# A change to a kernel

A Trainium2 kernel in raw Bass. Each change is traced through the code before it is run; then its result is given, and at the end why.

## The inputs

From the reference program:

~~~python
kernel_name = 'mk_prb_d2_jaxref_r8_6c0ae0'
~~~

The reference program's inputs, by name, type and shape:

~~~text
L0_attn_hidden_states: float32 [1, 2048, 256]
L0_attn_Wq: float32 [256, 256]
L0_attn_bq: float32 [256]
L0_attn_Wk: float32 [256, 256]
L0_attn_bk: float32 [256]
L0_attn_Wv: float32 [256, 256]
L0_attn_bv: float32 [256]
L0_attn_Wo: float32 [256, 256]
L0_attn_bo: float32 [256]
L0_ffn_router_gate: float32 [8, 256]
L0_ffn_expert_gate_up: float32 [8, 256, 256]
L0_ffn_expert_down: float32 [8, 128, 256]
L1_attn_Wq: float32 [256, 256]
L1_attn_bq: float32 [256]
L1_attn_Wk: float32 [256, 256]
L1_attn_bk: float32 [256]
L1_attn_Wv: float32 [256, 256]
L1_attn_bv: float32 [256]
L1_attn_Wg: float32 [256, 256]
L1_attn_bg: float32 [256]
L1_ffn_Wr: float32 [256, 1]
L1_ffn_br: float32 [1]
L1_ffn_W1: float32 [256, 1024]
L1_ffn_b1: float32 [1024]
L1_ffn_W2: float32 [1024, 256]
L1_ffn_b2: float32 [256]
~~~

## The kernel

This version passes the check below. Parts that the changes do not touch are left out, as marked.

~~~python
from contextlib import ExitStack
import numpy as np
import concourse.bass as bass
from concourse import mybir
F32 = mybir.dt.float32
BF16 = mybir.dt.bfloat16
ALU = mybir.AluOpType
ACT = mybir.ActivationFunctionType
AX = mybir.AxisListType
P = 128
T, E = 2048, 256
NT = T // P
BLK = 512
NB = T // BLK
TPB = BLK // P
KH = E // P
NH, HD = 16, 16
HG = 4
NG = NH // HG
QROWS = [0, 0, 1, 1, 0, 2]
KROWS = [0, 1, 0, 1, 2, 0]
CROWS = 16 * len(QROWS)
MROWS = 3
NEX, INTER = 8, 128
SLOTS = 256
DFF = 1024
FC = DFF // P
EPS = 1e-5
SCALE = 1.0 / HD ** 0.5
NIT = NG * NB
TWO_ONES = float(np.array([0x3F803F80], np.uint32).view(np.float32)[0])
GMASK = NIT - NB
NUNIT = NEX * NB
ROWS_BEFORE = [max(0, NG * HG * NB * NB * (u - 8) // (NUNIT - 8)) for u in range(NUNIT + 1)]
TURN_AT = {next(u for u in range(NUNIT) if ROWS_BEFORE[u] >= 64 * (L + 1)): L for L in range(NB - 1)}
RING = [n % 3 for n in range(63)] + [1]
BEFORE = [max([m for m in range(-64, n) if RING[m % 64] == RING[n]]) for n in range(64)]
S1_BANKS = (3, 6, 7)
PLAIN = HG * (NG - 1)
OUT_AT = (11, 13, 14, 15)
QRING = 8
def program(nc, x, wqk, bqk, cosT, sinT, wvr, bv, bo, wgu, wdn, wo, w4, b4, wrb, br, w1, b1, w2, b2, out):
    parts_d = nc.dram_tensor("parts_scratch", [3, NH, 2 * 8, 2, T], BF16).ap()
    den_d = nc.dram_tensor("den_scratch", [NIT, P, HG * BLK // P], F32).ap()
    max_d = nc.dram_tensor("max_scratch", [NIT, 3 * HG * TPB, P], BF16).ap()
    with ExitStack() as ctx:
        def sb(name, shape, dt=F32):
            return ctx.enter_context(nc.sbuf_tensor(name, shape, dt))
        def sem(name):
            return ctx.enter_context(nc.semaphore(name))
        ps = ctx.enter_context(nc.psum_tensor("ps", [P, 8, BLK], F32))
        xs = sb("xs", [P, NT, E])
        wide = sb("wide", [P, NG * T])
        kbig = sb("kbig", [P, NG * HG * T], BF16)
        qring = sb("qring", [P, QRING * HG * BLK], BF16)
        vall = sb("vall", [P, NT * NH * (HD + 1)])
        vst = sb("vst", [P, NT, HG, 32])
        prob = sb("prob", [P, 2, HG * BLK])
# ... lines 59 to 71 left out
        dcol = sb("dcol", [P, 2, HG * BLK // P])
        mneg = sb("mneg", [P, HG * TPB])
        mres = sb("mres", [P, HG * TPB])
        mpad = sb("mpad", [P, P], BF16)
        mt = sb("mt", [3 * HG * TPB, P], BF16)
        lg = sb("lg", [P, NT, NEX])
        rt = sb("rt", [P, 4, NT, NEX])
        rs = sb("rs", [P, 4, NT])
        wtok = sb("wtok", [P, NEX, NT])
        mpart = mpad[:, 0:3 * HG * TPB].rearrange("p (s n) -> p s n", s=3)
        xn = wide[:, 0:NT * E].rearrange("p (t e) -> p t e", t=NT)
        xnT = wide[:, NT * E:2 * NT * E].rearrange("p (k t) -> p k t", k=KH)
        outT = wide[:, :].rearrange("p (g t) -> p g t", g=NG)
        K = kbig[:, :].rearrange("p (c t) -> p c t", t=T)
        kf = kbig[:, HG * T:].bitcast(F32)
# ... lines 87 to 96 left out
        wvr_s = pf[:, 1024:1024 + KH * 264].rearrange("p (k n) -> p k n", k=KH)
        bv_s = pf[:, 1600:1856]
        bo_s = pf[:, 1856:2112]
        cmp = pf[:, 2112:2112 + NEX * NT * NEX].rearrange("p (a t e) -> p a t e", a=NEX, t=NT)
        moe = sb("moe", [P, 2, 768])
        wgu_s = [moe[:, j, 0:512].rearrange("p (k n) -> p k n", k=KH) for j in range(2)]
        wdn_s = [moe[:, j, 512:768] for j in range(2)]
        sg = [vst[:, 4 * j:4 * j + 4, :, :].rearrange("p a b c -> p (a b c)") for j in range(2)]
        hb = [vst[:, 8 + 4 * j:12 + 4 * j, :, :].rearrange("p a b c -> p (a b c)") for j in range(2)]
        dsc = [pf[:, 2048 * j:2048 * j + 1024].rearrange("p (a n) -> p a n", a=TPB) for j in range(2)]
        x_ld = [sem(f"x_ld{c}") for c in range(NB)]
        wqk_ld, tab_ld, wv_ld, wo_ld, w4_ld, wf_ld = (sem(n) for n in ("wqk_ld", "tab_ld", "wv_ld", "wo_ld", "w4_ld", "wf_ld"))
        ids, consts = sem("ids"), sem("consts")
        dve_s, act_s, pool_s = sem("dve_s"), sem("act_s"), sem("pool_s")
        var_ok, std_ok, xn_ok = sem("var_ok"), sem("std_ok"), sem("xn_ok")
        tr_done, xT_a, xT_v = sem("tr_done"), sem("xT_a"), sem("xT_v")
        qk_done, qk_ok = sem("qk_done"), sem("qk_ok")
        v_done, v_ok = sem("v_done"), sem("v_ok")
        rope_p, rope_in_free = sem("rope_p"), sem("rope_in_free")
        r_ok, rem_ok, hi_ok, mid_ok, lo_ok = (sem(n) for n in ("r_ok", "rem_ok", "hi_ok", "mid_ok", "lo_ok"))
        part_st = [sem("part_st0"), sem("part_st1")]
        lgx_ok, ex_ok, wt_ok = sem("lgx_ok"), sem("ex_ok"), sem("wt_ok")
        k_ld = [sem(f"k_ld{g}") for g in range(NG)]
        ones_ok = sem("ones_ok")
        q_ld = sem("q_ld")
        we_ld = [sem("we_ld0"), sem("we_ld1")]
        gu_done, silu_ok, h_ok, dn_done, dsc_ok, acc_ok = (sem(n) for n in ("gu_done", "silu_ok", "h_ok", "dn_done", "dsc_ok", "acc_ok"))
        s1_done, s1_read = sem("s1_done"), sem("s1_read")
        m_chain, mp_ok, mT_done, mt_ok, md_st, m_ld = (sem(n) for n in ("m_chain", "mp_ok", "mT_done", "mt_ok", "md_st", "m_ld"))
        st_done, exp_ok, pv_done, vst_ok = sem("st_done"), sem("exp_ok"), sem("pv_done"), sem("vst_ok")
# ... lines 127 to 133 left out
        w2_s = kbf[:, 4096:6144].rearrange("p (c n) -> p c n", c=FC)
        wo_s = kbf[:, 6144:7168].rearrange("p (g n) -> p g n", g=NG)
        wrb_s = kbf[:, 7168:7424].rearrange("p (k n) -> p k n", k=KH)
        b4_s = kbf[:, 7424:7432]
# ... lines 138 to 147 left out
        rT = wide[:, 2 * T:4 * T].rearrange("p (k t) -> p k t", k=KH)
        hT = vall[:, 0:2048].rearrange("p (c j) -> p c j", c=FC)
        fxT = vall[:, 2048:2560].rearrange("p (k j) -> p k j", k=KH)
        y = vall[:, 2560:3072].rearrange("p (k e) -> p k e", k=2)
# ... lines 152 to 172 left out
        def load_second(sp):
            sp.dma_start(wo_s, wo.rearrange("g p n -> p g n")).then_inc(wo_ld, 16)
            sp.dma_start(wrb_s, wrb.rearrange("(k p) n -> p k n", p=P)).then_inc(w4_ld, 16)
            sp.dma_start(b4_s, b4).then_inc(w4_ld, 16)
            sp.dma_start(br_s, br.partition_broadcast(P)).then_inc(w4_ld, 16)
            sp.dma_start(w4_s, w4.rearrange("(k p) n -> p k n", p=P)).then_inc(w4_ld, 16)
            sp.dma_start(w1_s, w1.rearrange("(k p) n -> p k n", p=P)).then_inc(wf_ld, 16)
            sp.dma_start(w2_s, w2.rearrange("(c p) n -> p c n", p=P)).then_inc(wf_ld, 16)
            sp.dma_start(b1_s, b1).then_inc(wf_ld, 16)
            sp.dma_start(b2_s, b2.partition_broadcast(P)).then_inc(wf_ld, 16)
        def tail_sp(sp):
            for c in range(NB):
                sp.wait_ge(y_ok, TPB * (c + 1))
                sp.dma_start(out[BLK * c:BLK * (c + 1), :].rearrange("(t p) e -> p t e", p=P),
                             xs[:, TPB * c:TPB * (c + 1), :]).then_inc(out_st, 16)
            sp.wait_ge(out_st, 16 * NB)
        def tail_pool(pool):
# ... lines 190 to 196 left out
            for i in range(NT):
                pool.wait_ge(xn_ok, NT + i + 1)
                pool.tensor_tensor(xs[:, i, :], xs[:, i, :], xn2[:, i, :], ALU.add).then_inc(xadd_ok, 1)
            def gate(w):
                b, h = divmod(w, KH)
                pool.wait_ge(dv_ok, w + 1)
                pool.wait_ge(ka_ok, 2 * w + 2)
                pool.tensor_tensor(rT[:, h, BLK * b:BLK * (b + 1)], tq_s[w % 2], gs_s[w % 2], ALU.mult).then_inc(rT_ok, 1)
            pool.wait_ge(lc_ok, 1)
            pool.wait_ge(lr_ok, NB)
# ... lines 207 to 212 left out
            gate(5)
            pool.tensor_tensor(eq, eq, mask.unsqueeze(1).to_broadcast([P, NT, P]), ALU.mult).then_inc(tie_ok, 1)
            gate(6)
            gate(7)
        def tail_pe(pe, project_out):
            def turn(c):
                pe.wait_ge(xn_ok, NT + TPB * (c + 1))
                if c >= 2:
                    pe.wait_ge(xT2_a, c - 1)
                    pe.wait_ge(xT2_v, c - 1)
                for h in range(KH):
                    for j in range(TPB):
                        mm = pe.transpose(ps[:, 2 * (c % 2) + h, P * j:P * (j + 1)],
                                          xn2[:, TPB * c + j, P * h:P * (h + 1)], ident[:, :])
                    mm.then_inc(tr2_done, 1)
# ... lines 228 to 275 left out
            def turn_sel(n):
                k, c = divmod(n, NB)
                if n == 1:
                    pe.wait_ge(w_ok, 1)
                if n >= 2:
                    pe.wait_ge(sT_ok, n - 1)
                for i in range(TPB):
                    mm = pe.transpose(ps[:, 6 + n % 2, P * i:P * (i + 1)], sel[:, TPB * c + i, P * k:P * (k + 1)], ident[:, :])
                mm.then_inc(sT_done, 1)
# ... lines 285 to 308 left out
        def tail_act(act):
# ... lines 310 to 329 left out
            for k in range(KH):
                act.wait_ge(fx_done, k + 1)
                act.activation(fxT[:, k, :], ps[:, k, 0:SLOTS], ACT.Copy).then_inc(fx_ok, 1)
            def take_sel(n):
                k, c = divmod(n, NB)
                act.wait_ge(sT_done, n + 1)
                act.activation(selT[:, k, BLK * c:BLK * (c + 1)], ps[:, 6 + n % 2, :], ACT.Copy).then_inc(sT_ok, 1)
            take_sel(0)
            act.wait_ge(wf_ld, 64)
# ... lines 339 to 343 left out
        def take_turned(act, c):
            act.wait_ge(tr2_done, 2 * c + 1)
            act.activation(xnT2[:, 0, BLK * c:BLK * (c + 1)], ps[:, 2 * (c % 2), :], ACT.Copy).then_inc(xT2_a, 1)
        def tail_dve(dve):
            n_rank = [0]
            def link(ins):
                n_rank[0] += 1
                ins.then_inc(rank_s, 1)
                dve.wait_ge(rank_s, n_rank[0])
            def norm2(c):
                dve.wait_ge(std_ok, NB + 1)
                link(dve.reciprocal(rstd[:, TPB * c:TPB * (c + 1)], std[:, TPB * c:TPB * (c + 1)]))
                for i in range(TPB * c, TPB * (c + 1)):
                    dve.tensor_scalar(xn2[:, i, :], xs[:, i, :], mv[:, i, 0:1], rstd[:, i:i + 1],
                                      ALU.subtract, ALU.mult).then_inc(xn_ok, 1)
            def turned(c):
                dve.wait_ge(tr2_done, 2 * c + 2)
                dve.tensor_copy(xnT2[:, 1, BLK * c:BLK * (c + 1)], ps[:, 1 + 2 * (c % 2), :]).then_inc(xT2_v, 1)
# ... lines 362 to 373 left out
            dve.wait_ge(lc_ok, 1)
            dve.tensor_scalar(gm[:, 1:2], gm[:, 0:1], -1.0, None, ALU.mult).then_inc(gm_ok, 1)
            dve.wait_ge(tconst, 4)
            dve.wait_ge(wo_done, NT)
            dve.memset(cnt[:, 1, 0:1], 0.0)
            def rank(i):
                l = lcol[:, i:i + 1]
                link(dve.tensor_scalar(junk[:, P * i:T], lrow[:, P * i:T], l, 0.0, ALU.is_gt, ALU.add, accum_out=cnt[:, 0, i:i + 1]))
                if i:
                    link(dve.tensor_scalar(junk[:, 0:P * i], lrow[:, 0:P * i], l, 0.0, ALU.is_ge, ALU.add, accum_out=cnt[:, 1, i:i + 1]))
            for w in range(NB * KH):
# ... lines 385 to 394 left out
                dve.scalar_tensor_tensor(out=tq_s[w % 2], in0=ps[:, 4 * (w % 2) + 3, :], scalar=b4_s[:, 6 + h:7 + h], in1=st_s[h][b % 2],
                                         op0=ALU.add, op1=ALU.mult).then_inc(dv_ok, 1)
                rank(2 * w)
                rank(2 * w + 1)
# ... lines 399 to 405 left out
            for n in range(8):
                dve.wait_ge(rt_done, n + 1)
                xc = xs[:, 2 * n:2 * n + 2, :]
                dve.tensor_tensor(xc, ps[:, 6 + n % 2, :].rearrange("p (t e) -> p t e", t=2), xc, ALU.add).then_inc(rt_add, 1)
            dve.wait_ge(ew_ok, 1)
            dve.scalar_tensor_tensor(out=ew[:, 1, :], in0=cnt[:, 3, :], scalar=SLOTS - 0.5, in1=ew[:, 0, :],
                                     op0=ALU.is_lt, op1=ALU.mult).then_inc(em_ok, 1)
            dve.wait_ge(z_done, 1)
            link(dve.tensor_reduce(gm[:, 2:3], ps[:, 7, 0:NT], AX.X, ALU.add))
            link(dve.reciprocal(gm[:, 3:4], gm[:, 2:3]))
            dve.tensor_scalar(ew[:, 2, :], ew[:, 1, :], gm[:, 3:4], None, ALU.mult).then_inc(w_ok, 1)
            dve.wait_ge(wf_ld, 64)
            for k in range(2):
                dve.wait_ge(y1_done, k + 1)
                dve.tensor_tensor(y[:, k, :], ps[:, k, 0:E], b2_s, ALU.add).then_inc(y1_ok, 1)
            dve.wait_ge(rt_add, 8)
            dve.wait_ge(w_ok, 1)
            for i in range(NT):
                dve.wait_ge(sc_done, i + 1)
                dve.scalar_tensor_tensor(out=xs[:, i, :], in0=ps[:, 2 + i % 4, 0:E], scalar=ew[:, 2, i:i + 1], in1=xs[:, i, :],
                                         op0=ALU.mult, op1=ALU.add).then_inc(y_ok, 1)
        mturn = ps[:, 5, 0:P // 2].bitcast(BF16)
        mbank = mturn[0:3 * HG * TPB, :]
        block = ctx.enter_context(nc.Block())
        def chain(eng, s, start=0):
            n = [start]
            def link(ins):
                n[0] += 1
                ins.then_inc(s, 1)
                eng.wait_ge(s, n[0])
            return link
        def is_first(it):
            return isinstance(it, int) and it == 0
        def q_slot(it, rows, h, off, n):
            return qring[0:rows, bass.ds((it & (QRING - 1)) * (HG * BLK) + (h * BLK + off), n)]
        def k_part(it, rows, h, off, n):
            return kbig[0:rows, bass.ds((it & GMASK) * T + (h * T + off), n)]
        @block.sync
        def _(sp):
# ... lines 445 to 449 left out
            def load_expert(e, j, free=None):
                if free is not None:
                    sp.wait_ge(dn_done, free)
                sp.dma_start(wgu_s[j], wgu[bass.ds(e, 1), :, :].rearrange("a (k p) n -> p (a k) n", p=P)).then_inc(we_ld[j], 16)
                sp.dma_start(wdn_s[j], wdn[bass.ds(e, 1), :, :].rearrange("a p n -> p (a n)")).then_inc(we_ld[j], 16)
# ... lines 455 to 463 left out
            def operand_rows(w, part, head, col, n):
                return parts_d[part, head:head + HG, :, w, col:col + n].rearrange("h r n -> r h n")
            def load_k(g):
                for r, part in enumerate(KROWS):
                    sp.dma_start(K[16 * r:16 * r + 16, HG * g:HG * (g + 1), :],
                                 operand_rows(1, part, HG * g, 0, T)).then_inc(k_ld[g], 16)
            def load_q(L, free=None):
                slot, head, col = (L & (QRING - 1)) * (HG * BLK), L & GMASK, (L & 3) * BLK
                if free is not None:
                    sp.wait_ge(st_done, free)
                for r, part in enumerate(QROWS):
                    dst = qring[16 * r:16 * r + 16, bass.ds(slot, HG * BLK)]
                    sp.dma_start(dst.rearrange("p (h n) -> p h n", h=HG),
                                 operand_rows(0, part, head, col, BLK)).then_inc(q_ld, 16)
            load_k(0)
            for L in range(QRING):
                load_q(L)
                sp.wait_ge(q_ld, 96 * (L + 1))
            for g in range(1, NG):
                load_k(g)
            def store_max(L):
                dst = qring[CROWS:CROWS + MROWS, bass.ds((L & (QRING - 1)) * (HG * BLK), HG * BLK)]
                sp.wait_ge(mt_ok, L + 1)
                sp.dma_start(max_d[bass.ds(L, 1), :, :].rearrange("a r p -> (a r) p"), mt[:, :]).then_inc(md_st, 16)
                sp.wait_ge(md_st, L * 16 + 16)
                sp.dma_start(dst, max_d[bass.ds(L, 1), :, :].rearrange("a (s r) p -> (a s) (r p)", s=3)).then_inc(m_ld, 16)
            for u in range(NUNIT):
                if u in TURN_AT:
                    store_max(TURN_AT[u])
                    sp.wait_ge(m_ld, 16 * (TURN_AT[u] + 1))
                if u % NB == 0 and 0 < u // NB < NEX - 1:
                    load_expert(u // NB + 1, (u // NB + 1) % 2, free=TPB * u)
            store_max(NB - 1)
            sp.wait_ge(m_ld, 16 * NB)
            for it in range(1, NIT):
                sp.wait_ge(o_ok, it)
                sp.dma_start(dcol[:, 0, :], osb[HD:P:32, :].rearrange("h (a n) -> h a n", a=P // HG)).then_inc(dn_ld, 16)
                if it <= NIT - QRING:
                    sp.wait_ge(q_ld, 96 * (it + 7))
                    load_q(it + 7, free=it * 64)
                if it == 9:
                    load_second(sp)
# ... lines 506 to 518 left out
        def _(pool):
# ... lines 520 to 527 left out
            pool.affine_select(out=selb[:, :].rearrange("p (g j) -> p g j", g=HG),
                               in_=selb[:, :].rearrange("p (g j) -> p g j", g=HG), compare_op=ALU.not_equal, fill=1.0,
                               base=-HD, pattern=[[-32, HG], [0, 32]], channel_multiplier=1).then_inc(consts, 1)
            vv = vall[:, :].rearrange("p (c d) -> p c d", d=HD + 1)
            pool.memset(vv[:, :, HD:HD + 1], 1.0).then_inc(consts, 1)
            for b in range(NB):
                pool.wait_ge(qk_ok, 4 * (b + 1))
# ... lines 535 to 537 left out
                c = cos_s[:, BLK * b:BLK * (b + 1)]
                s = sin_s[:, BLK * b:BLK * (b + 1)]
                pool.tensor_tensor(tmp[:, 2, :, :], qk[:, b % 2, 2:4, :], c.unsqueeze(1).to_broadcast([P, 2, BLK]), ALU.mult).then_inc(rope_p, 1)
                pool.tensor_tensor(tmp[:, 3, :, :], qk[:, b % 2, 0:2, :], s.unsqueeze(1).to_broadcast([P, 2, BLK]), ALU.mult).then_inc(rope_p, 1)
            pool.wait_ge(xn_ok, NT)
            pool.wait_ge(wv_ld, 48)
            for c in range(NB):
                xc = xs[:, TPB * c:TPB * (c + 1), :]
                pool.tensor_tensor(xc, xc, bo_s.unsqueeze(1).to_broadcast([P, TPB, E]), ALU.add).then_inc(acc_ok, 1)
            pool.wait_ge(lo_ok, NB)
            pool.wait_ge(acc_ok, NB)
            pool.memset(kbig[CROWS:P, :].bitcast(F32), TWO_ONES).then_inc(ones_ok, 1)
            pool.wait_ge(ones_ok, 1)
            with pool.Fori(0, NEX // 2) as pr:
                for k in range(8):
                    b = k % NB
                    pool.wait_ge(dsc_ok, pr * 8 + k + 1)
                    pool.wait_ge(acc_ok, pr * 8 + k + 1)
                    xc = xs[:, TPB * b:TPB * (b + 1), :]
                    pool.tensor_tensor(xc, xc, dsc[k % 2], ALU.add).then_inc(acc_ok, 1)
            v4 = vall[:, :].rearrange("p (t n) -> p t n", t=NT)
            pool.wait_ge(dn_done, 4 * 4 * NEX)
            pool.wait_ge(v_ok, NT)
            pool.memset(vst[:, :, :, :], 0.0).then_inc(nrm_ok, 1)
            pool.wait_ge(nrm_ok, 1)
            def stage_v(it, kt):
                src = v4[:, kt, bass.ds((it & GMASK) * (HD + 1), HG * (HD + 1))]
                pool.tensor_copy(vst[:, kt, :, 0:HD + 1], src.rearrange("p (h d) -> p h d", h=HG)).then_inc(vst_ok, 1)
            for kt in range(NT):
                stage_v(0, kt)
            def normalise(it):
                if isinstance(it, int) and it == NIT - 1:
                    pool.wait_ge(den_ok, 4)
                else:
                    pool.wait_ge(den_ld, it * 64 + 64)
                pool.tensor_tensor(wide[:, bass.ds((it & GMASK) * (T // HG) + (it & 3) * BLK, BLK)], osb[:, :], den[:, :],
                                   ALU.mult).then_inc(nrm_ok, 1)
            for kt in range(NT):
                pool.wait_ge(pv_done, kt + 1)
# ... lines 577 to 587 left out
        def _(pe):
# ... lines 589 to 596 left out
            for n in range(4 * NB):
# ... lines 598 to 606 left out
                mm.then_inc(qk_done, 1)
            pe.wait_ge(wv_ld, 48)
            for i in range(NT):
                if i < 8:
                    pe.wait_ge(qk_ok, i + 9)
                else:
                    pe.wait_ge(v_ok, i - 7)
                for h in range(KH):
                    mm = pe.matmul(ps[:, i % 8, 0:E + NEX], xnT[:, h, P * i:P * (i + 1)], wvr_s[:, h, :],
                                   start=(h == 0), stop=(h == KH - 1))
                mm.then_inc(v_done, 1)
            def pass1(it, kt, kb):
                h, i = divmod(kt, TPB)
                n = 4 * kt + kb
                pe.wait_ge(s1_read, 256 + 2 if is_first(it) and BEFORE[n] < 0 else it * 64 + (256 + 2 + BEFORE[n] + 1))
                pe.matmul(ps[:, S1_BANKS[RING[n]], :], q_slot(it + 4, CROWS, h, P * i, P), k_part(it + 4, CROWS, h, BLK * kb, BLK),
                          start=True, stop=True).then_inc(s1_done, 1)
            def expert_down(k, j, i):
                pe.matmul(ps[:, 4 + i // 2, E * (i % 2):E * (i % 2 + 1)], hb[k % 2][:, P * i:P * (i + 1)], wdn_s[j],
                          start=True, stop=True).then_inc(dn_done, 1)
            def await_down(u):
                pe.wait_ge(h_ok, u + 3)
                pe.wait_ge(acc_ok, u + 4)
            def row_scores(c):
                L, h, i, kb = c // 64, c // 16 % HG, c // 4 % TPB, c % NB
                if c == 0:
                    pe.wait_ge(k_ld[0], 96)
                if c % 64 == 0:
                    pe.wait_ge(q_ld, 96 * (L + 1))
                pe.wait_ge(s1_read, c + 1)
                pe.matmul(ps[:, 6 + c % 2, :], q_slot(L, CROWS, h, P * i, P), k_part(0, CROWS, h, BLK * kb, BLK),
                          start=True, stop=True).then_inc(s1_done, 1)
            def max_transpose(L):
                pe.wait_ge(mp_ok, L + 1)
                pe.transpose(mturn, mpad[:, :], identb[:, :]).then_inc(mT_done, 1)
            pe.wait_ge(v_ok, NT)
            for u in range(NUNIT + 1):
                k = u % 8
                j, b = divmod(k, NB)
                if u < NUNIT:
                    c0, n = ROWS_BEFORE[u], ROWS_BEFORE[u + 1] - ROWS_BEFORE[u]
                    if b == 0:
                        pe.wait_ge(we_ld[j], u // 8 * 32 + 32)
                    pe.wait_ge(h_ok, u + 1)
                for step in range(8):
                    if step < 4 and u < NUNIT:
                        w, h = divmod(step, KH)
                        mm = pe.matmul(ps[:, 2 * (k % 2) + w, :], wgu_s[j][:, h, P * w:P * (w + 1)],
                                       xnT[:, h, BLK * b:BLK * (b + 1)], start=(h == 0), stop=(h == KH - 1))
                        if h == KH - 1:
                            mm.then_inc(gu_done, 1)
                        if step == 1 and u in TURN_AT:
                            pe.wait_ge(acc_ok, u + 3)
                            max_transpose(TURN_AT[u])
                    if step >= 4 and u:
                        if step == 4:
                            await_down(u - 1)
                            if u in TURN_AT:
                                pe.wait_ge(mt_ok, TURN_AT[u] + 1)
                        expert_down((u - 1) % 8, (u - 1) // NB % 2, step - 4)
                    if u < NUNIT:
                        for c in range(c0 + step * n // 8, c0 + (step + 1) * n // 8):
                            row_scores(c)
            pe.wait_ge(dsc_ok, 4 * NEX)
            def before_plain(it, n):
                return {4: 3, 5: 1, 6: 2, 7: None}.get(n, n - 4) if it == PLAIN else n - 4
            def scores(it, kt, h):
                n = 4 * kt + h
                if n == 0:
                    pe.wait_ge(m_ld, it * 16 + 16)
                    pe.wait_ge(q_ld, it * 96 + 96)
                before, bank = BEFORE[n], RING[n]
                if isinstance(it, int) and 64 * it + n >= 64 * PLAIN + 4:
                    before, bank = before_plain(it, n), n % 4
                if before is not None and (not is_first(it) or before >= 0):
                    pe.wait_ge(exp_ok, it * 64 + (before + 1))
                pe.matmul(ps[:, bank, :], k_part(it, CROWS + MROWS, h, P * kt, P),
                          q_slot(it, CROWS + MROWS, h, 0, BLK), start=True, stop=True).then_inc(st_done, 1)
            def values(it, kt):
                pe.wait_ge(exp_ok, it * 64 + (4 * kt + 4))
                pe.wait_ge(vst_ok, it * 16 + (kt + 1))
                if kt == 0 and not is_first(it):
                    pe.wait_ge(o_ok, it)
                for h in range(HG):
                    mm = pe.matmul(ps[32 * h:32 * h + 32, 4, :], vst[:, kt, h, :], prob[:, kt % 2, BLK * h:BLK * (h + 1)],
                                   start=(kt == 0), stop=(kt == NT - 1))
                mm.then_inc(pv_done, 1)
            def spread_den(it):
                pe.wait_ge(o_ok, it + 1)
                pe.wait_ge(mt_ok, NIT)
                pe.matmul(ps[:, 5, :], selb[:, :], osb[:, :], start=True, stop=True).then_inc(lb_done, 1)
            def project_out(i):
                pe.wait_ge(nrm_ok, 14 + i // TPB)
                if i >= 2:
                    pe.wait_ge(wo_read, i - 1)
                for g in range(NG):
                    mm = pe.matmul(ps[:, 6 + i % 2, 0:E], outT[:, g, P * i:P * (i + 1)], wo_s[:, g, :],
                                   start=(g == 0), stop=(g == NG - 1))
                mm.then_inc(wo_done, 1)
# ... lines 706 to 735 left out
            with pe.Fori(1, 12) as it:
                iteration(it, False, True, False, True)
            pe.wait_ge(s1_read, 64 * 16 + 2)
            iteration(12, False, False, False, True)
            pe.wait_ge(wo_ld, 16)
# ... lines 741 to 745 left out
        def _(act):
            act.dma_start(wqk_s, wqk.rearrange("(k p) n -> p k n", p=P)).then_inc(wqk_ld, 16)
            act.dma_start(bqk_s[:, :], bqk).then_inc(wqk_ld, 16)
            act.dma_start(wvr_s, wvr.rearrange("(k p) n -> p k n", p=P)).then_inc(wv_ld, 16)
            act.dma_start(bv_s, bv.partition_broadcast(P)).then_inc(wv_ld, 16)
            act.dma_start(bo_s, bo.partition_broadcast(P)).then_inc(wv_ld, 16)
            for c in range(NB):
                act.wait_ge(var_ok, c + 1)
                act.activation(std[:, TPB * c:TPB * (c + 1)], mv[:, TPB * c:TPB * (c + 1), 1], ACT.Sqrt,
                               bias=epsc[:, :]).then_inc(std_ok, 1)
            for c in range(NB):
                act.wait_ge(tr_done, 2 * c + 1)
                act.activation(xnT[:, 0, BLK * c:BLK * (c + 1)], ps[:, 2 * c, :], ACT.Copy).then_inc(xT_a, 1)
            def high(b):
                act.wait_ge(r_ok, 2 * b + 2)
                if b >= 2:
                    act.wait_ge(part_st[b % 2], 48)
                act.activation(prt[:, b % 2, 0, :, :], rotb[:, b % 2, :, :], ACT.Copy).then_inc(hi_ok, 1)
            def middle(b):
                act.wait_ge(rem_ok, b + 1)
                act.activation(prt[:, b % 2, 1, :, :], rem[:, :, :], ACT.Copy).then_inc(mid_ok, 1)
            act.wait_ge(wqk_ld, 32)
            for b in range(NB + 1):
                for a in range(4 if b < NB else 0):
                    n = 4 * b + a
                    act.wait_ge(qk_done, n + 1)
                    if b >= 2:
                        act.wait_ge(r_ok, 2 * b - 2)
                    act.activation(qk[:, b % 2, a, :], ps[:, n % 8, :], ACT.Identity, bias=bqk_s[:, a:a + 1]).then_inc(qk_ok, 1)
                if b:
                    high(b - 1)
                    middle(b - 1)
            act.wait_ge(lgx_ok, 1)
            act.activation(rt[:, 1, :, :], rt[:, 0, :, :], ACT.Exp).then_inc(ex_ok, 1)
            def silu(u, k):
                act.wait_ge(gu_done, u * 2 + 1)
                act.wait_ge(h_ok, u + 1)
                act.activation(sg[k % 2], ps[:, 2 * (k % 2), :], ACT.Silu).then_inc(silu_ok, 1)
            def scaled(u, k, e):
                act.wait_ge(acc_ok, u + 3)
                for i in range(TPB):
                    if i % 2 == 0:
                        act.wait_ge(dn_done, u * 4 + (i + 2))
                    t = TPB * (k % NB) + i
                    ins = act.activation(dsc[k % 2][:, i, :], ps[:, 4 + i // 2, E * (i % 2):E * (i % 2 + 1)], ACT.Copy,
                                         scale=wtok[:, e:e + 1, t] if isinstance(e, int) else wtok[:, bass.ds(e, 1), t])
                ins.then_inc(dsc_ok, 1)
            act.wait_ge(wt_ok, 1)
            def units(pr, n):
                for k in range(8):
                    if k < n:
                        silu(pr * 8 + (k + 1), (k + 1) % 8)
                    scaled(pr * 8 + k, k, pr * 2 + k // NB)
            silu(0, 0)
            with act.Fori(0, NEX // 2 - 1) as pr:
                units(pr, 8)
            units(NEX // 2 - 1, 7)
            def exps(it, kt, h, plain):
                n = 4 * kt + h
                bank = n % 4 if plain and not (isinstance(it, int) and n < 4) else RING[n]
                act.wait_ge(st_done, it * 64 + (n + 1))
                if h == 0 and (not is_first(it) or kt >= 2):
                    act.wait_ge(pv_done, it * 16 + (kt - 1))
                act.activation(prob[:, kt % 2, BLK * h:BLK * (h + 1)], ps[:, bank, :], ACT.Exp, scale=SCALE).then_inc(exp_ok, 1)
            def take_sums(it):
                act.wait_ge(pv_done, it * 16 + 16)
                act.wait_ge(nrm_ok, it + 1)
                act.activation(osb[:, :], ps[:, 4, :], ACT.Copy).then_inc(o_ok, 1)
            act.wait_ge(acc_ok, 4 * NEX + 4)
            def iteration(it, plain=False):
                for kt in range(NT):
                    for h in range(HG):
                        exps(it, kt, h, plain)
                        if kt == 0 and h == 1 and not is_first(it):
                            take_sums(it - 1)
# ... lines 821 to 823 left out
            iteration(PLAIN, True)
            with act.Fori(PLAIN + 1, NIT) as it:
                iteration(it, True)
            take_sums(NIT - 1)
            tail_act(act)
        @block.vector
        def _(dve):
            link = chain(dve, dve_s)
            dve.memset(mpad[:, :], 0.0)
            link(dve.memset(epsc[:, :], EPS))
            def stats1(c):
                dve.wait_ge(x_ld[c], 16)
                for i in range(TPB * c, TPB * (c + 1)):
                    ins = dve.bn_stats(stats[:, i, :], xs[:, i, :])
                link(ins)
                for i in range(TPB * c, TPB * (c + 1)):
                    ins = dve.bn_aggr(mv[:, i, :], stats[:, i, :])
                ins.then_inc(var_ok, 1)
            def norm1(c):
                dve.wait_ge(std_ok, c + 1)
                link(dve.reciprocal(rstd[:, TPB * c:TPB * (c + 1)], std[:, TPB * c:TPB * (c + 1)]))
                for i in range(TPB * c, TPB * (c + 1)):
                    dve.tensor_scalar(xn[:, i, :], xs[:, i, :], mv[:, i, 0:1], rstd[:, i:i + 1],
                                      ALU.subtract, ALU.mult).then_inc(xn_ok, 1)
            stats1(0)
            for c in range(1, NB):
# ... lines 850 to 855 left out
            def rotate(b):
                dve.wait_ge(qk_ok, 4 * (b + 1))
                dve.wait_ge(tab_ld, 32)
                if b:
                    dve.wait_ge(r_ok, 2 * b)
                c = cos_s[:, BLK * b:BLK * (b + 1)].unsqueeze(1).to_broadcast([P, 2, BLK])
                s = sin_s[:, BLK * b:BLK * (b + 1)].unsqueeze(1).to_broadcast([P, 2, BLK])
                dve.tensor_tensor(tmp[:, 0, :, :], qk[:, b % 2, 0:2, :], c, ALU.mult)
                link(dve.tensor_tensor(tmp[:, 1, :, :], qk[:, b % 2, 2:4, :], s, ALU.mult))
                dve.tensor_tensor(rotb[:, b % 2, 0:2, :], tmp[:, 0, :, :], tmp[:, 1, :, :], ALU.subtract).then_inc(r_ok, 1)
                dve.wait_ge(rope_p, 2 * b + 2)
                dve.tensor_tensor(rotb[:, b % 2, 2:4, :], tmp[:, 2, :, :], tmp[:, 3, :, :], ALU.add).then_inc(r_ok, 1)
            def split(b):
                dve.wait_ge(hi_ok, b + 1)
                dve.wait_ge(r_ok, 2 * b + 2)
                if b:
                    dve.wait_ge(lo_ok, b)
                dve.tensor_tensor(rem[:, :, :], rotb[:, b % 2, :, :], prt[:, b % 2, 0, :, :], ALU.subtract).then_inc(rem_ok, 1)
            def low(b):
                dve.wait_ge(mid_ok, b + 1)
                dve.wait_ge(rem_ok, b + 1)
                dve.tensor_tensor(prt[:, b % 2, 2, :, :], rem[:, :, :], prt[:, b % 2, 1, :, :], ALU.subtract).then_inc(lo_ok, 1)
            def take_v(i):
                dve.wait_ge(v_done, i + 1)
                dst = vall[:, i * NH * (HD + 1):(i + 1) * NH * (HD + 1)].rearrange("p (h d) -> p h d", h=NH)[:, :, 0:HD]
                dve.tensor_tensor(dst, ps[:, i % 8, 0:E].rearrange("p (h d) -> p h d", h=NH),
                                  bv_s.rearrange("p (h d) -> p h d", h=NH), ALU.add)
                dve.tensor_copy(lg[:, i, :], ps[:, i % 8, E:E + NEX]).then_inc(v_ok, 1)
            for b in range(NB):
                rotate(b)
                if b:
                    low(b - 1)
                if b < NB - 1:
                    split(b)
            dve.wait_ge(wv_ld, 48)
            for i in range(8):
                take_v(i)
            split(NB - 1)
            for i in range(8, NT):
                take_v(i)
            low(NB - 1)
            dve.wait_ge(v_ok, NT)
            link(dve.tensor_reduce(rs[:, 0, :], lg[:, :, :], AX.X, ALU.max))
            dve.tensor_tensor(rt[:, 0, :, :], lg[:, :, :], rs[:, 0, :].unsqueeze(2).to_broadcast([P, NT, NEX]), ALU.subtract).then_inc(lgx_ok, 1)
            dve.wait_ge(ex_ok, 1)
            link(dve.tensor_reduce(rs[:, 1, :], rt[:, 1, :, :], AX.X, ALU.add))
            link(dve.reciprocal(rs[:, 2, :], rs[:, 1, :]))
            link(dve.tensor_tensor(rt[:, 2, :, :], rt[:, 1, :, :], rs[:, 2, :].unsqueeze(2).to_broadcast([P, NT, NEX]), ALU.mult))
            for e in range(NEX):
                mine = rt[:, 2, :, e:e + 1]
                ins = dve.tensor_tensor(cmp[:, e, :, 0:e + 1], mine.to_broadcast([P, NT, e + 1]), rt[:, 2, :, 0:e + 1], ALU.is_gt)
                if e < NEX - 1:
                    ins = dve.tensor_tensor(cmp[:, e, :, e + 1:], mine.to_broadcast([P, NT, NEX - 1 - e]), rt[:, 2, :, e + 1:], ALU.is_ge)
            link(ins)
            link(dve.tensor_reduce(rt[:, 0, :, :], cmp.rearrange("p a t e -> p t e a"), AX.X, ALU.add))
            link(dve.scalar_tensor_tensor(out=rt[:, 3, :, :], in0=rt[:, 0, :, :], scalar=1.5, in1=rt[:, 2, :, :],
                                          op0=ALU.is_lt, op1=ALU.mult))
            link(dve.tensor_reduce(rs[:, 3, :], rt[:, 3, :, :], AX.X, ALU.add))
            link(dve.reciprocal(rs[:, 0, :], rs[:, 3, :]))
            dve.tensor_tensor(wtok[:, :, :].rearrange("p e t -> p t e"), rt[:, 3, :, :],
                              rs[:, 0, :].unsqueeze(2).to_broadcast([P, NT, NEX]), ALU.mult).then_inc(wt_ok, 1)
            dve.wait_ge(wt_ok, 1)
            dve.memset(mneg[:, :], 0.0).then_inc(h_ok, 2)
            dve.memset(mres[:, :], 0.0).then_inc(s1_read, 2)
            def row_max(n, dst, bank):
                dve.wait_ge(s1_done, n)
                dve.tensor_reduce(dst, ps[:, bank, :], AX.X, ALU.max).then_inc(s1_read, 1)
            def max_parts(L, src):
                def step(j, ins):
                    ins.then_inc(m_chain, 1)
                    dve.wait_ge(m_chain, L * 5 + j)
                step(1, dve.tensor_reduce(mres[:, :].rearrange("p (h t) -> p h t", h=HG), src, AX.X, ALU.max))
                step(2, dve.tensor_scalar(mneg[:, :], mres[:, :], -1.0, None, ALU.mult))
                step(3, dve.tensor_copy(mpart[:, 0, :], mneg[:, :]))
                step(4, dve.tensor_tensor(mres[:, :], mneg[:, :], mpart[:, 0, :], ALU.subtract))
                step(5, dve.tensor_copy(mpart[:, 1, :], mres[:, :]))
                dve.tensor_tensor(mpart[:, 2, :], mres[:, :], mpart[:, 1, :], ALU.subtract).then_inc(mp_ok, 1)
            def take_max(L):
                dve.wait_ge(mT_done, L + 1)
                if not is_first(L):
                    dve.wait_ge(md_st, L * 16)
                dve.tensor_copy(mt[:, :], mbank).then_inc(mt_ok, 1)
            m4 = mraw[:, :].rearrange("p (b h t k) -> p b h t k", h=HG, b=NB, t=TPB)
            for u in range(NUNIT):
                k = u % 8
                c0, n = ROWS_BEFORE[u], ROWS_BEFORE[u + 1] - ROWS_BEFORE[u]
                for r in range(n + 1):
                    if r == 3 * n // 8:
                        dve.wait_ge(silu_ok, u + 1)
                        dve.wait_ge(gu_done, 2 * u + 2)
                        dve.tensor_tensor(hb[k % 2], sg[k % 2], ps[:, 2 * (k % 2) + 1, :], ALU.mult).then_inc(h_ok, 1)
                        if u in TURN_AT:
                            take_max(TURN_AT[u])
                    if r < n:
                        c = c0 + r
                        row_max(c + 1, mraw[:, c:c + 1], 6 + c % 2)
                        if c % 64 == 63 and c < 192:
                            dve.wait_ge(s1_read, c + 3)
                            max_parts(c // 64, m4[:, c // 64, :, :, :])
            dve.wait_ge(s1_read, 256 + 2)
            mit = mnew[:, :].rearrange("p (h t k) -> p h t k", h=HG, t=TPB)
            def invert_spread(it):
                dve.wait_ge(dn_ld, it * 16 + 16)
                dve.reciprocal(dcol[:, 1, :], dcol[:, 0, :]).then_inc(inv_ok, 1)
            def invert(it, c):
                if c == 0:
                    dve.wait_ge(lb_done, 1)
                    dve.wait_ge(nrm_ok, it + 1)
                dve.reciprocal(den[:, P * c:P * (c + 1)], ps[:, 5, P * c:P * (c + 1)]).then_inc(den_ok, 1)
            def add_projected(i):
                dve.wait_ge(wo_done, i + 1)
                dve.tensor_tensor(xs[:, i, :], ps[:, 6 + i % 2, 0:E], xs[:, i, :], ALU.add).then_inc(wo_read, 1)
                dve.wait_ge(wo_read, i + 1)
                dve.bn_stats(stats[:, i, :], xs[:, i, :]).then_inc(st2_ok, 1)
                dve.wait_ge(st2_ok, i + 1)
                dve.bn_aggr(mv[:, i, :], stats[:, i, :]).then_inc(var2_ok, 1)
            def iteration(it, first, pass_1, max_before, out_tiles=()):
                if max_before:
                    dve.wait_ge(s1_read, it * 64 + 258)
                    max_parts(it + 3, mit)
                for kt in range(NT):
# ... lines 977 to 993 left out
            iteration(12, False, False, True)
            dve.wait_ge(acc_ok, 4 * NEX + 4)
            for it in range(13, NIT):
                iteration(it, False, False, False, range(TPB * (it - 13), TPB * (it - 12)))
# ... lines 998 to 1002 left out
def kernel(**inputs):
# ... lines 1004 to 1015 left out
    cosT = c(np.tile(np.cos(angle).astype(np.float32), (NH, 1)))
    sinT = c(np.tile(np.sin(angle).astype(np.float32), (NH, 1)))
# ... lines 1018 to 1025 left out
    feeds = dict(
        x=c(a["L0_attn_hidden_states"][0]), wqk=wqk, bqk=bqk, cosT=cosT, sinT=sinT, wvr=wvr, bv=a["L0_attn_bv"], bo=a["L0_attn_bo"],
        wgu=wgu, wdn=c(a["L0_ffn_expert_down"]), wo=woT.reshape(NG, P, E), w4=w4, b4=b4,
        wrb=c(np.tile(a["L1_ffn_Wr"], (1, P))), br=a["L1_ffn_br"], w1=a["L1_ffn_W1"], b1=c(a["L1_ffn_b1"].reshape(FC, P).T),
# ... lines 1030 to 1032 left out
    aps = {k: nc.dram_tensor(f"in_{k}", feeds[k].shape, mybir.dt.from_np(feeds[k].dtype), kind="ExternalInput").ap() for k in feeds}
    out = nc.dram_tensor("out_0", (T, E), F32, kind="ExternalOutput").ap()
# ... lines 1035 to 1038 left out
~~~

## The check

Each version is built for the chip and then run in the instruction-level simulator with its race detector on. The run must end, and the outputs must be finite and agree with the reference within bounds. A version can fail by a data race, a semaphore race, a deadlock, NaN or inf, wrong values, a read of memory that it has not written, or a refusal by the build. The simulator fills memory that was never written with NaN and refuses most reads of bytes that still belong to an earlier tile.

## Change 1, to the kernel above

~~~diff
--- before.py
+++ after.py
@@ -31,12 +31,15 @@
 TWO_ONES = float(np.array([0x3F803F80], np.uint32).view(np.float32)[0])
 GMASK = NIT - NB
 NUNIT = NEX * NB
-ROWS_BEFORE = [max(0, NG * HG * NB * NB * (u - 8) // (NUNIT - 8)) for u in range(NUNIT + 1)]
+ROW_UNIT = 4
+ROWS_BEFORE = [max(0, NG * HG * NB * NB * (u - ROW_UNIT) // (NUNIT - ROW_UNIT)) for u in range(NUNIT + 1)]
 TURN_AT = {next(u for u in range(NUNIT) if ROWS_BEFORE[u] >= 64 * (L + 1)): L for L in range(NB - 1)}
 RING = [n % 3 for n in range(63)] + [1]
 BEFORE = [max([m for m in range(-64, n) if RING[m % 64] == RING[n]]) for n in range(64)]
 S1_BANKS = (3, 6, 7)
 PLAIN = HG * (NG - 1)
+V_AFTER_HIGH = {NB - 2: range(0, 6), NB - 1: range(12, NT)}
+V_AFTER_MIDDLE = {NB - 2: range(6, 12)}
 OUT_AT = (11, 13, 14, 15)
 QRING = 8
 def program(nc, x, wqk, bqk, cosT, sinT, wvr, bv, bo, wgu, wdn, wo, w4, b4, wrb, br, w1, b1, w2, b2, out):
@@ -111,7 +114,7 @@
         var_ok, std_ok, xn_ok = sem("var_ok"), sem("std_ok"), sem("xn_ok")
         tr_done, xT_a, xT_v = sem("tr_done"), sem("xT_a"), sem("xT_v")
         qk_done, qk_ok = sem("qk_done"), sem("qk_ok")
-        v_done, v_ok = sem("v_done"), sem("v_ok")
+        v_done, v_ok, vb_ok = sem("v_done"), sem("v_ok"), sem("vb_ok")
         rope_p, rope_in_free = sem("rope_p"), sem("rope_in_free")
         r_ok, rem_ok, hi_ok, mid_ok, lo_ok = (sem(n) for n in ("r_ok", "rem_ok", "hi_ok", "mid_ok", "lo_ok"))
         part_st = [sem("part_st0"), sem("part_st1")]
@@ -476,11 +479,11 @@
                     sp.dma_start(dst.rearrange("p (h n) -> p h n", h=HG),
                                  operand_rows(0, part, head, col, BLK)).then_inc(q_ld, 16)
             load_k(0)
-            for L in range(QRING):
+            def load_q_alone(L):
                 load_q(L)
                 sp.wait_ge(q_ld, 96 * (L + 1))
-            for g in range(1, NG):
-                load_k(g)
+            for L in range(NB):
+                load_q_alone(L)
             def store_max(L):
                 dst = qring[CROWS:CROWS + MROWS, bass.ds((L & (QRING - 1)) * (HG * BLK), HG * BLK)]
                 sp.wait_ge(mt_ok, L + 1)
@@ -493,6 +496,12 @@
                     sp.wait_ge(m_ld, 16 * (TURN_AT[u] + 1))
                 if u % NB == 0 and 0 < u // NB < NEX - 1:
                     load_expert(u // NB + 1, (u // NB + 1) % 2, free=TPB * u)
+                    n = u // NB
+                    if n % 2:
+                        load_k(n // 2 + 1)
+                    elif NB + n - 1 < QRING:
+                        load_q_alone(NB + n - 2)
+                        load_q_alone(NB + n - 1)
             store_max(NB - 1)
             sp.wait_ge(m_ld, 16 * NB)
             for it in range(1, NIT):
@@ -544,8 +553,14 @@
             for c in range(NB):
                 xc = xs[:, TPB * c:TPB * (c + 1), :]
                 pool.tensor_tensor(xc, xc, bo_s.unsqueeze(1).to_broadcast([P, TPB, E]), ALU.add).then_inc(acc_ok, 1)
+            pool.wait_ge(v_ok, NT)
+            v5 = vall[:, :].rearrange("p (t h d) -> p t h d", t=NT, h=NH)
+            for i in range(NT):
+                vi = v5[:, i, :, 0:HD]
+                pool.tensor_tensor(vi, vi, bv_s.rearrange("p (h d) -> p h d", h=NH), ALU.add).then_inc(vb_ok, 1)
             pool.wait_ge(lo_ok, NB)
             pool.wait_ge(acc_ok, NB)
+            pool.wait_ge(vb_ok, NT)
             pool.memset(kbig[CROWS:P, :].bitcast(F32), TWO_ONES).then_inc(ones_ok, 1)
             pool.wait_ge(ones_ok, 1)
             with pool.Fori(0, NEX // 2) as pr:
@@ -557,7 +572,7 @@
                     pool.tensor_tensor(xc, xc, dsc[k % 2], ALU.add).then_inc(acc_ok, 1)
             v4 = vall[:, :].rearrange("p (t n) -> p t n", t=NT)
             pool.wait_ge(dn_done, 4 * 4 * NEX)
-            pool.wait_ge(v_ok, NT)
+            pool.wait_ge(vb_ok, NT)
             pool.memset(vst[:, :, :, :], 0.0).then_inc(nrm_ok, 1)
             pool.wait_ge(nrm_ok, 1)
             def stage_v(it, kt):
@@ -639,10 +654,11 @@
             def max_transpose(L):
                 pe.wait_ge(mp_ok, L + 1)
                 pe.transpose(mturn, mpad[:, :], identb[:, :]).then_inc(mT_done, 1)
-            pe.wait_ge(v_ok, NT)
             for u in range(NUNIT + 1):
                 k = u % 8
                 j, b = divmod(k, NB)
+                if u < 2:
+                    pe.wait_ge(v_ok, 10 + 2 * u)
                 if u < NUNIT:
                     c0, n = ROWS_BEFORE[u], ROWS_BEFORE[u + 1] - ROWS_BEFORE[u]
                     if b == 0:
@@ -660,6 +676,8 @@
                             max_transpose(TURN_AT[u])
                     if step >= 4 and u:
                         if step == 4:
+                            if u == 1:
+                                pe.wait_ge(v_ok, NT)
                             await_down(u - 1)
                             if u in TURN_AT:
                                 pe.wait_ge(mt_ok, TURN_AT[u] + 1)
@@ -764,6 +782,15 @@
             def middle(b):
                 act.wait_ge(rem_ok, b + 1)
                 act.activation(prt[:, b % 2, 1, :, :], rem[:, :, :], ACT.Copy).then_inc(mid_ok, 1)
+            def take_v(i):
+                act.wait_ge(v_done, i + 1)
+                dst = vall[:, i * NH * (HD + 1):(i + 1) * NH * (HD + 1)].rearrange("p (h d) -> p h d", h=NH)[:, :, 0:HD]
+                act.activation(dst, ps[:, i % 8, 0:E].rearrange("p (h d) -> p h d", h=NH), ACT.Copy)
+                act.activation(lg[:, i, :], ps[:, i % 8, E:E + NEX], ACT.Copy).then_inc(v_ok, 1)
+            def silu(u, k):
+                act.wait_ge(gu_done, u * 2 + 1)
+                act.wait_ge(h_ok, u + 1)
+                act.activation(sg[k % 2], ps[:, 2 * (k % 2), :], ACT.Silu).then_inc(silu_ok, 1)
             act.wait_ge(wqk_ld, 32)
             for b in range(NB + 1):
                 for a in range(4 if b < NB else 0):
@@ -774,14 +801,17 @@
                     act.activation(qk[:, b % 2, a, :], ps[:, n % 8, :], ACT.Identity, bias=bqk_s[:, a:a + 1]).then_inc(qk_ok, 1)
                 if b:
                     high(b - 1)
+                    for i in V_AFTER_HIGH.get(b - 1, ()):
+                        take_v(i)
+                    if b == NB:
+                        silu(0, 0)
                     middle(b - 1)
+                    for i in V_AFTER_MIDDLE.get(b - 1, ()):
+                        take_v(i)
             act.wait_ge(lgx_ok, 1)
             act.activation(rt[:, 1, :, :], rt[:, 0, :, :], ACT.Exp).then_inc(ex_ok, 1)
-            def silu(u, k):
-                act.wait_ge(gu_done, u * 2 + 1)
-                act.wait_ge(h_ok, u + 1)
-                act.activation(sg[k % 2], ps[:, 2 * (k % 2), :], ACT.Silu).then_inc(silu_ok, 1)
             def scaled(u, k, e):
+                act.wait_ge(wt_ok, 1)
                 act.wait_ge(acc_ok, u + 3)
                 for i in range(TPB):
                     if i % 2 == 0:
@@ -790,13 +820,11 @@
                     ins = act.activation(dsc[k % 2][:, i, :], ps[:, 4 + i // 2, E * (i % 2):E * (i % 2 + 1)], ACT.Copy,
                                          scale=wtok[:, e:e + 1, t] if isinstance(e, int) else wtok[:, bass.ds(e, 1), t])
                 ins.then_inc(dsc_ok, 1)
-            act.wait_ge(wt_ok, 1)
             def units(pr, n):
                 for k in range(8):
                     if k < n:
                         silu(pr * 8 + (k + 1), (k + 1) % 8)
                     scaled(pr * 8 + k, k, pr * 2 + k // NB)
-            silu(0, 0)
             with act.Fori(0, NEX // 2 - 1) as pr:
                 units(pr, 8)
             units(NEX // 2 - 1, 7)
@@ -830,6 +858,8 @@
         def _(dve):
             link = chain(dve, dve_s)
             dve.memset(mpad[:, :], 0.0)
+            dve.memset(mneg[:, :], 0.0).then_inc(h_ok, 2)
+            dve.memset(mres[:, :], 0.0).then_inc(s1_read, 2)
             link(dve.memset(epsc[:, :], EPS))
             def stats1(c):
                 dve.wait_ge(x_ld[c], 16)
@@ -875,24 +905,16 @@
                 dve.wait_ge(mid_ok, b + 1)
                 dve.wait_ge(rem_ok, b + 1)
                 dve.tensor_tensor(prt[:, b % 2, 2, :, :], rem[:, :, :], prt[:, b % 2, 1, :, :], ALU.subtract).then_inc(lo_ok, 1)
-            def take_v(i):
-                dve.wait_ge(v_done, i + 1)
-                dst = vall[:, i * NH * (HD + 1):(i + 1) * NH * (HD + 1)].rearrange("p (h d) -> p h d", h=NH)[:, :, 0:HD]
-                dve.tensor_tensor(dst, ps[:, i % 8, 0:E].rearrange("p (h d) -> p h d", h=NH),
-                                  bv_s.rearrange("p (h d) -> p h d", h=NH), ALU.add)
-                dve.tensor_copy(lg[:, i, :], ps[:, i % 8, E:E + NEX]).then_inc(v_ok, 1)
+            def hidden(u):
+                dve.wait_ge(silu_ok, u + 1)
+                dve.wait_ge(gu_done, 2 * u + 2)
+                dve.tensor_tensor(hb[u % 2], sg[u % 2], ps[:, 2 * (u % 2) + 1, :], ALU.mult).then_inc(h_ok, 1)
             for b in range(NB):
                 rotate(b)
                 if b:
                     low(b - 1)
-                if b < NB - 1:
-                    split(b)
-            dve.wait_ge(wv_ld, 48)
-            for i in range(8):
-                take_v(i)
-            split(NB - 1)
-            for i in range(8, NT):
-                take_v(i)
+                split(b)
+            hidden(0)
             low(NB - 1)
             dve.wait_ge(v_ok, NT)
             link(dve.tensor_reduce(rs[:, 0, :], lg[:, :, :], AX.X, ALU.max))
@@ -915,8 +937,6 @@
             dve.tensor_tensor(wtok[:, :, :].rearrange("p e t -> p t e"), rt[:, 3, :, :],
                               rs[:, 0, :].unsqueeze(2).to_broadcast([P, NT, NEX]), ALU.mult).then_inc(wt_ok, 1)
             dve.wait_ge(wt_ok, 1)
-            dve.memset(mneg[:, :], 0.0).then_inc(h_ok, 2)
-            dve.memset(mres[:, :], 0.0).then_inc(s1_read, 2)
             def row_max(n, dst, bank):
                 dve.wait_ge(s1_done, n)
                 dve.tensor_reduce(dst, ps[:, bank, :], AX.X, ALU.max).then_inc(s1_read, 1)
@@ -937,13 +957,11 @@
                 dve.tensor_copy(mt[:, :], mbank).then_inc(mt_ok, 1)
             m4 = mraw[:, :].rearrange("p (b h t k) -> p b h t k", h=HG, b=NB, t=TPB)
             for u in range(NUNIT):
-                k = u % 8
                 c0, n = ROWS_BEFORE[u], ROWS_BEFORE[u + 1] - ROWS_BEFORE[u]
                 for r in range(n + 1):
                     if r == 3 * n // 8:
-                        dve.wait_ge(silu_ok, u + 1)
-                        dve.wait_ge(gu_done, 2 * u + 2)
-                        dve.tensor_tensor(hb[k % 2], sg[k % 2], ps[:, 2 * (k % 2) + 1, :], ALU.mult).then_inc(h_ok, 1)
+                        if u:
+                            hidden(u)
                         if u in TURN_AT:
                             take_max(TURN_AT[u])
                     if r < n:
~~~

### Trace

1. Hunks in order.
 - Constants: `ROW_UNIT = 4` reshapes `ROWS_BEFORE` and `TURN_AT`; `V_AFTER_HIGH` and `V_AFTER_MIDDLE` are new.
 - Semaphore `vb_ok` is new.
 - SP: only q slots 0..3 load first; k groups 1..3 and q slots 4..7 move into the unit loop.
 - Pool: sixteen in-place `bv_s` adds on `vall`, with `vb_ok` waits before the ones memset and before staging.
 - PE: `v_ok` NT splits into 10, 12 and NT (banks 0..7).
 - ACT: gains `take_v` (`vall`, `lg`) and an early `silu(0, 0)`; the `wt_ok` wait moves into `scaled`.
 - DVE: memsets of `mneg` and `mres` move to the start (`h_ok`, `s1_read`); `take_v` goes; `split(3)`, `hidden(0)`, `low(3)` are now in that order; unit 0 skips `hidden`.

2. Row schedule. `ROWS_BEFORE[u]` = 256(u-4)//28: 0 at 4, 9 at 5, 18 at 6, 64 at 11, 128 at 18, 192 at 25, 256 at 32. `TURN_AT` = {11:0, 18:1, 25:2}. Does `max_transpose(0)` at unit 11 find its parts? Row 63 is the last row of unit 10, and DVE runs `max_parts(0, ...)` there before unit 11. The transpose writes bank 5 after `acc_ok` u+3 = 14, which is 4 + 10, so units 0..9 are added and bank 5 is free; `expert_down(10)` waits `mt_ok` 1. The same holds at 18 and 25, where the counts are exact multiples of 64.

3. Does the PE/DVE interleave lock? In unit 4, n = 9. DVE reads 3*9//8 = 3 rows, then waits `gu_done` 10. PE issues rows up to 3 after step 2, then step 3 raises `gu_done`. Row c needs `s1_read` c+1 = 2 + (c-2) + 1, the read of row c-2. No cycle at n = 9 or 10.

4. SP loads. Unit 4: expert 2, `load_k(1)`. Unit 8: expert 3, q 4 and 5. Unit 11: `store_max(0)`. Unit 12: `load_k(2)`. Unit 16: q 6 and 7. Unit 18: `store_max(1)`. Unit 20: `load_k(3)`. Unit 24: expert 7 only, since 4+6-1 = 9. Unit 25: `store_max(2)`. All groups and slots are covered once. The PE wait `q_ld` 96 at row 0 cannot be met by mixed DMAs, since `load_q_alone` waits the full count before the next load. At `it` = 1 SP waits 96*8 = 768, and eight loads give 768.

5. Does `pass1(0, ...)` read slot 4 before it lands? `scores` at n = 0 waits `m_ld` 16. `store_max(0)` is issued at unit 11, after SP waited `q_ld` 576 at unit 8. For `it` = 1, `m_ld` 32 comes after unit 18, past slots 6 and 7. Slot `it + 4` is therefore covered once `scores` has waited. The order inside PE's `iteration` and its `k_ld[1..3]` waits are left out; nothing is claimed of them.

6. ACT `take_v`. At b = 3: `high(2)`, tiles 0..5, `middle(2)`, tiles 6..11. At b = 4: `high(3)`, tiles 12..15, `silu(0, 0)`, `middle(3)`. Each tile 0..15 is taken once, in order. PE tile 8 waits `v_ok` 1 and tile 15 waits `v_ok` 8, matching bank i%8. Tile 0 needs `qk_ok` 9, given by the reader of bank 0 at n = 8. The increment sits on the second activation; the Trainium skill's "PSUM" page describes the ScalarE queue as strict FIFO, and the first activation reads the same bank before it. ScalarE may read PSUM and write fp32 SBUF with strides.

7. PSUM at the handover. Unit 0 writes banks 0 and 1: last users are tiles 8 and 9, so `v_ok` 10. Unit 1 writes 2 and 3: tiles 10 and 11, so `v_ok` 12. `expert_down(0)` writes 4 and 5 after `v_ok` 16. Rows in 6 and 7 begin at unit 4. Unit 2 reuses 0 and 1 after `h_ok` 3 = 2 + `hidden(0)`. Every bank has its wait.

8. Is there a cycle around `hidden(0)`? DVE at b = 3: `rotate(3)` needs `qk_ok` 16; `low(2)` needs `mid_ok` 3, which ACT gives after tiles 0..5; `split(3)` needs `hi_ok` 4, and `high(3)` needs `r_ok` 8 and `part_st[1]` 48, the block 1 stores whose `low(1)` ran at b = 2. Then `hidden(0)` needs `silu_ok` 1 and `gu_done` 2. PE unit 0 needs `v_ok` 10, `we_ld[0]` 32 and `h_ok` 1; `h_ok` is 2 from the start. `silu(0, 0)` needs `gu_done` 1. `middle(3)` follows and `low(3)` waits for it. The open link is `we_ld[0]`: the calls for experts 0 and 1 are in left-out SP lines. If they came behind the last `lo_ok` wait there would be a lock, but no printed line says so.

9. `rem` and `prt`. `split(3)` waits `lo_ok` 3, so `low(2)` has read `rem`; `middle(2)` read it before `mid_ok` 3. `middle(3)` waits `rem_ok` 4. Clean.

10. Routing. DVE waits `v_ok` NT before reducing `lg`. `exp` comes on ACT after `middle(3)`, then `silu(1)`, then `scaled(0)` with `wt_ok` 1. DVE reaches `wt_ok` needing only `ex_ok`, and ACT gives it before any `wt_ok` wait. `silu(1)` needs `gu_done` 3 from unit 1 steps 0 and 1, which wait on nothing of DVE beyond `h_ok` 2. `hidden(1)` runs at u = 1, r = 0. `hidden(u)` keeps the parity of k.

11. Buffers. `dsc[1]` is `pf` 2048..3071, overlapping `cmp` (2112..3135) and the end of `bo_s`. `scaled(1)` waits `wt_ok`, after the linked `cmp` reduce, and `acc_ok` 4, after the `bo_s` adds. `bv_s` (1600..1855), now read later, meets neither `dsc[0]` (0..1023) nor `dsc[1]` nor `cmp`. `sg` and `hb` lie in `vst`, a tensor of its own; the printed lines show no early use.

12. Pool bias. It waits `wv_ld` 48 (already) and `v_ok` NT, then adds 16 x 16 values per tile over 0..HD-1, leaving the ones column. The operands are SBUF fp32, legal on Pool. The sum is the same fp32 sum as before. `stage_v` runs after `vb_ok` NT. `acc_ok` 4 is raised before these waits, so `await_down(0)` is fed. The ones memset waits `lo_ok` 4, which needs no later Pool work.

13. Early memsets. `mneg` and `mres` are next written in `max_parts`, on the same engine and after many waits. `h_ok` and `s1_read` are incremented by DVE alone, so their arithmetic is unchanged. DVE's dropped `wv_ld` wait went with its `bv_s` read.

14. Weighing. No fault follows from the printed lines. The riskiest new access is PE's unit 0 write to banks 0 and 1 while ACT still drains tiles, closed by `pe.wait_ge(v_ok, 10 + 2 * u)`. The remaining doubt is the unseen place of the first expert load, along with aliases in left-out lines. The forecast is a pass.

Verdict before the run: it passes the check (chance of passing: 82 in 100).

### Result

The version passed the check.

## Why change 1 passed

A near version failed with a data race:

~~~text
RaceCondition: Single-core race (core 0)
READ(qring) without proper synchronization with prior op WRITE(qring) that updates q_ld to 784, but this READ only waited on q_ld >= 768. The prior op is SDMA packets on HWDGE queue of SP (qSPDynamicHW) engines 0,1,2,3,4,5,6,7,8,9,10,11,12,13,14,15 (#110 on engine 0).
Prior Instruction I-196 :  SP DMACopy out=[dt.bfloat16@qring_set:[[16384, 16], [512, 4], [1, 512]]] in=[dt.bfloat16@parts_scratch_set+524288:[[4096, 16], [65536, 4], [1, 512]]] queue=qSPDynamicHW mode=Copy oob_is_err=True cce_op=AluOpType.bypass single_packet=False ant_dge_precooked=True  update:S[q_ld]+=16
[cut]
~~~

From that version to this one:

~~~diff
--- before.py
+++ after.py
@@ -500,5 +500,5 @@
                     if n % 2:
                         load_k(n // 2 + 1)
-                    else:
+                    elif NB + n - 1 < QRING:
                         load_q_alone(NB + n - 2)
                         load_q_alone(NB + n - 1)
~~~

The tightest place is reuse of the query ring. `QRING` is 8, so load 8 shares slot 0 with load 0, which `scores(0, ...)` still has to read after the expert units.

The unit loop calls `load_q_alone` with no `free`, so those loads never wait on `st_done`. The guard `elif NB + n - 1 < QRING` keeps them inside the ring: n = 2 gives 4 + 2 - 1 = 5 and loads 4 and 5. n = 4 gives 7 and loads 6 and 7. n = 6 gives 9 and loads nothing. Load 8 then goes out only through `load_q(it + 7, free=it * 64)` at `it` = 1, behind `st_done` 64, and the wait `96 * (it + 7)` = 768 matches eight loads.

With plain `else:`, n = 6 issues loads 8 and 9 early. The message fits: `q_ld` 784 is 768 + 16, the first DMA of load 8. Its source offset 524288 is 8 heads of 65536, so head 8, and the destination is slot 0. The message names no reader. It is likely `scores(0, ...)`, whose own wait is `q_ld` 96 and whose 768 comes through SP's earlier wait.

The rule, from the code: a ring slot may be refilled only after its last reader.

On a chip. No chip run of this version is shown, and a pass in the simulator leaves that open.

The trace in hindsight. The forecast was right. Step 4 decided it, with "expert 7 only, since 4+6-1 = 9" and eight loads making 768; the near run confirms the importance of that guard. Step 14 named PE's unit 0 write as the riskiest access, while the near version broke at the ring. Step 5's cover of slot `it + 4` is shown in print for the first trips only; from `it` = 4 on it rests on left-out lines. Steps 8 and 14 left open where experts 0 and 1 are loaded, and step 11 the early use of `vst`; the pass settles both for the simulator.

To carry over. When ring loads are moved into another loop without their `free` wait, list the load index at every trip, the last included, and check that none reaches the ring size before the old slot's last reader. Then check that the later loop's first semaphore count equals the loads issued.
